# A change to a kernel

A Trainium2 kernel in raw Bass. Each change is traced through the code before it is run; then its result is given, and at the end why.

## The inputs

From the reference program:

~~~python
kernel_name = 'mk_xattn_ffn_d1_seqx_r4_b8bc81'
~~~

The reference program's inputs, by name, type and shape:

~~~text
x: float32 [8, 112, 1024]
ctx_4096: float32 [8, 375, 1024]
L0_xattn_Wq: float32 [1024, 4096]
L0_xattn_Wk: float32 [1024, 512]
L0_xattn_Wv: float32 [1024, 512]
L0_xattn_Wo: float32 [4096, 1024]
L0_ffn_gate_w: float32 [1024, 8]
L0_ffn_up_w: float32 [1024, 2048]
L0_ffn_down_w: float32 [2048, 1024]
L0_ffn_fc1_w: float32 [1024, 512]
L0_ffn_fc2_w: float32 [512, 1024]
L0_ffn_expert_w: float32 [512, 512]
L0_ffn_ln_gamma: float32 [1024]
L0_ffn_ln_beta: float32 [1024]
~~~

## The kernel

This version passes the check below. Parts that the changes do not touch are left out, as marked.

~~~python
from contextlib import ExitStack
import concourse.bass as bass
from concourse import mybir
F32 = mybir.dt.float32
F32R = mybir.dt.float32r
ALU = mybir.AluOpType
ACT = mybir.ActivationFunctionType
AX = mybir.AxisListType
P = 128
B, SQ, HID = 8, 112, 1024
SC = 375
NH, NKV, D = 32, 4, 128
G = NH // NKV
INT, LAT, NE = 2048, 512, 8
KEYS = SC + SQ
KP = 488
# ... lines 17 to 20 left out
ROWS = B * SQ
RT = ROWS // P
PARTS = ((0, 4 * P), (4 * P, ROWS))
HALF = ROWS // 2
NK = HID // P
# ... lines 26 to 28 left out
SLAB = NK * P
# ... lines 30 to 35 left out
P_WO = 0
N_WO_SLABS = 14
P_SEG2 = P_WO + (NKV - 1) * N_WO_SLABS
P_FC1 = P_SEG2 + NK
P_EXP = P_FC1 + LAT // P
P_FC2 = P_EXP + LAT // P // 2
P_FFN = P_FC2 + 4
N_POS = P_FFN
F_PAIRS = INT // (2 * P)
F_BLOCKS = ("A11", "S2", "A12", "S3", "S1", "A22", "S4")
F_TILES = {2: (0, 0), 4: (1, 1), 5: (1, 0), 6: (0, 1)}
# ... lines 47 to 52 left out
W_SUMS = ("T1", "T4", "T3", "T2")
# ... lines 54 to 57 left out
    return [min(max(r * P - b * SQ, 0), SQ) for r in (3, 6)]
def slab_ended(a):
    return PAIR_AT[a // 2] + 1 if a % 2 == 0 else PAIR_AT[a // 2 + 1]
ROW_SLABS = ((0, 0), (0, 1), (1, 0), (1, 1), (2, 0), (3, 0), (2, 1), (3, 1))
FC2_SLABS = ((0, 0), (1, 0), (0, 1), (1, 1))
def slot_of(p):
    return (p - P_SEG2) % 4
def row_products(what, p0):
    single = [(what, r, ROW_SLABS[a][1], (p0 + a,)) for a in range(4) for r in range(RT)]
    at = {(r, eh): (what + "_last", r, eh, (p0 + 4 + 2 * eh, p0 + 5 + 2 * eh)) for r in range(RT) for eh in range(2)}
    paired = [[at[0, 0], at[1, 0], at[0, 1], at[1, 1]]] + [[at[r, 0], at[r, 1]] for r in range(2, RT)]
    return single, paired
def both(what, r):
    return [(what, r, 0), (what, r, 1)]
# ... lines 72 to 80 left out
N_COMB = 7
LAST_QUAD = {3: (0, 1, 2), 4: (3, 4), 5: (5, 6)}
WO_SINGLE, WO_PAIRED = row_products("wo", P_SEG2)
SEG2 = WO_SINGLE + [g for j, tiles in enumerate(WO_PAIRED) for g in tiles + both("n", j)] + weave(
# ... lines 85 to 92 stand in the diff
    return {j: sorted(p for p in last if last[p] == j) for j in last.values()}
C_LAT = N_CTX * B
C_VL = C_LAT + 2 * NKV
# ... lines 96 to 102 stand in the diff
    for g in segment:
        out.append(out[-1] + (g[0] in WITH_HI))
    return out
H_SEG2 = hi_before(SEG2, C_WO)
def xattn_ffn(nc, x, ctxT, slabs, wkv, gate, gamma, beta, out):
    with ExitStack() as top:
        def sb(name, cols, dt=F32):
            return top.enter_context(nc.sbuf_tensor(name, [P, cols], dt))
        def sem(name):
            return top.enter_context(nc.semaphore(name))
        def sems(name, n):
            return [sem(f"{name}{j}") for j in range(n)]
        def dram(name, shape):
            return nc.dram_tensor(name, shape, F32).ap()
# ... lines 117 to 119 left out
        kl_d = dram("k_latents_scratch", (NKV, P, 2, ROWS))
        v_d = dram("v_scratch", (NKV, B, P, 8 * D))
        t_d = dram("output_weight_sums_scratch", (NKV - 1, 4, 2, P, 4, 2 * P))
        x2_d = dram("x2_beta_scratch", (ROWS, HID))
        with nc.sbuf_tensor("act_region", [P, 2 * 2 * NK * KP], F32R) as RA:
            pass
        RA_RAW = sb("act_region_unrounded", 2 * 2 * NK * KP)
# ... lines 127 to 135 stand in the diff
        RAW = sb("slab_raw", 2 * SLAB)
        with nc.sbuf_tensor("tile_region_rounded", [P, 4268], F32R) as FB_R:
            pass
        FB = sb("tile_region", 4268)
        YR = sb("y_region", B * HID)
        ident = sb("ident", P)
        gate_raw = sb("gate_raw", NK * NE)
        small = sb("small", 240)
        def part(t, at, n):
            return t[:, at:at + n]
        def f32(ap):
            return ap.bitcast(F32)
# ... lines 148 to 168 left out
        T_WORDS = 4 * HALF
# ... lines 170 to 177 left out
        X2_ALL = [part(RB, l * NK * ROWS, NK * ROWS).rearrange("p (k n) -> p k n", k=NK) for l in range(2)]
        X2 = [[t[:, :, first:end] for t in X2_ALL] for first, end in PARTS]
        def x2_block(kh, h):
            return [t[:, 4 * kh:4 * kh + 4, h * HALF:(h + 1) * HALF] for t in X2_ALL]
        F_WORDS = 4 * HALF
        F11, F21, F12, F22 = x2_block(0, 0), x2_block(1, 0), x2_block(0, 1), x2_block(1, 1)
        F_T2, F_T3, F_T4 = [[part(RA, (2 * i + l) * F_WORDS, F_WORDS).rearrange("p (k n) -> p k n", k=4) for l in range(2)]
                            for i in range(3)]
        F_ROWS = {"A11": F11, "S2": F_T2, "A12": F21, "S3": F_T3, "S1": F12, "A22": F_T4, "S4": F22}
        F_OUT = {"T2": F_T2, "T3": F_T3, "T1": F12, "T4": F_T4}
# ... lines 188 to 198 stand in the diff
        def s_block(i):
            return [part(RB, S_AT + (2 * i + l) * ROW_BLOCK, ROW_BLOCK).rearrange("p (k n) -> p k n", k=4) for l in range(2)]
        S1, S2, S3 = [s_block(i) for i in range(3)]
        S4 = A21
        S_END = S_AT + 6 * ROW_BLOCK
        assert S_END + SLAB <= SLOT_AT[0] + 2 * QC + 2 * KP
        ROW_OPERAND = {"A11": A11, "A12": A12, "A22": A22, "S1": S1, "S2": S2, "S3": S3, "S4": S4}
        WS = [[part(RC, (2 * s + l) * SLAB, SLAB) for l in range(2)] for s in range(2)]
        WS += [[part(RD, l * SLAB, SLAB) for l in range(2)], [part(RB, 2 * NK * ROWS + l * SLAB, SLAB) for l in range(2)]]
        WW = WS[0:3] + [[part(RB, S_END, SLAB), part(RA, 2 * NK * ROWS, SLAB)]]
# ... lines 209 to 217 left out
        T2, T3, T4 = [t_block(RB, i * 2 * T_WORDS) for i in range(3)]
        T1 = B12
# ... lines 220 to 245 left out
        Y = part(YR, 0, RT * HID).rearrange("p (r e) -> p r e", r=RT)
# ... lines 247 to 254 left out
        rw = small[:, 72:72 + RT]
        lg = small[:, 80:80 + RT * NE]
        top8 = small[:, 144:144 + RT * NE]
        bank = [top.enter_context(nc.psum_tensor(f"bank{j}", [P, 512], F32)) for j in range(8)]
        GB = [bank[7], bank[3], bank[4], bank[5]]
        SB, AV = bank[0:3], bank[5:7]
        order = [GB[j] for j in range(4)]
        LAST_USE = [j for j in range(4) if order[j] is not bank[5]]
        TB = [order[j] for j in LAST_USE]
        LAST_USE.append([j for j in range(4) if order[j] is bank[5]][0])
        RING = [0, 1, 2, 0, 1, 2, 0]
        FREED_BY = [0, 0, 0, 1, 2, 3, 4]
        UNIT_BANKS, LN_BANK = bank[0:7], bank[7]
# ... lines 268 to 281 stand in the diff
        s_sst = sems("weight_sums_stored", 2)
        s_wr = sems("weight_block_loaded", 7)
        s_sum = sems("weight_sums", 2)
# ... lines 285 to 324 left out
        s_mm = sem("group_done")
        s_hi = sem("hi_of_group")
        s_ev = sem("group_taken")
        s_up = sem("up_product_done")
        s_first_p = sem("first_up_product_copied")
        s_upc = sem("up_products_combined")
        s_sq = sem("hidden_block_squared")
        s_hhi = sem("hi_of_hidden_block")
        s_hlo = sem("lo_of_hidden_block")
        s_ur = {name: sem(f"up_block_{name}_loaded") for name in ("A11", "A12", "A21", "A22")}
        s_usum = sem("up_block_sums")
# ... lines 336 to 341 stand in the diff
        s_fthi = sem("hi_of_row_block_sum")
        s_ftlo = sem("lo_of_row_block_sum")
        s_relu = sem("relu_done")
# ... lines 345 to 405 left out
        def _(sp):
            def row_slab(first, kp, eh):
                return slabs[first + 4 * eh:first + 4 * eh + 4, :, 2 * P * kp:2 * P * (kp + 1)].rearrange("m p c -> p m c")
# ... lines 409 to 413 left out
            def slab_no(p):
                return T_WO + (NKV - 1) * NK + p - P_SEG2
            def fc2_slab(a):
                kp, eh = FC2_SLABS[a]
                at = 512 * eh + 2 * P * kp
                return slabs[slab_no(P_FC2):slab_no(P_FFN), :, at:at + 2 * P].rearrange("m p c -> p m c")
            def next_slab(p):
# ... lines 421 to 427 left out
                if p < P_SEG2 + NK:
                    sp.dma_start(rows, row_slab(slab_no(P_SEG2), *ROW_SLABS[p - P_SEG2])).then_inc(s_raw[p % 2], 16)
                    return
                if P_FC2 <= p < P_FFN:
                    sp.dma_start(RAWS[p % 2].rearrange("p (m c) -> p m c", m=4),
                                 fc2_slab(p - P_FC2)).then_inc(s_raw[p % 2], 16)
# ... lines 434 to 557 left out
            def load_y(j):
                r = Y_ORDER[j]
                sp.dma_start(Y[:, r, :], x[r * P:(r + 1) * P, :]).then_inc(s_y[j // 2], 16)
# ... lines 561 to 571 left out
            for n in range(1, NKV * B - 1):
# ... lines 573 to 578 left out
                if j == 0 and kv > 0:
                    sp.wait_ge(s_mm, C_WO + N_WO * (kv - 1) + PAIR_AT[6])
                load_qk((n + 1) // B, (n + 1) % B, n + 1, (n + 1) % 2)
                first = 1 if kv == 0 else 0
# ... lines 583 to 602 left out
                if sums and j == B - 1:
# ... lines 604 to 607 left out
                    if kv < NKV - 2:
                        sp.wait_ge(s_mm, C_WO + N_WO * kv + PAIR_AT[6])
# ... lines 610 to 618 left out
            for j, g in enumerate(SEG2):
                for p in ended.get(j, []):
                    next_slab(p + 6)
                if g[0] == "n" and g[2] == 1:
                    r = g[1]
                    sp.wait_ge(s_x2b, r + 1)
                    sp.dma_start(x2_d[r * P:(r + 1) * P, :], Y[:, r, :]).then_inc(s_x2st, 16)
            def load_x2(r):
                sp.dma_start(XB[r % 3], x2_d[r * P:(r + 1) * P, :]).then_inc(s_xin[r % 3], 16)
            def ffn_slab(j):
                return slabs[slab_no(P_FFN) + j]
            def load_up(p, name):
                m = 2 * p + int(name[1]) - 1
# ... lines 632 to 641 stand in the diff
            for p in range(F_PAIRS):
                more = p + 1 < F_PAIRS
# ... lines 644 to 650 stand in the diff
                        sp.wait_ge(s_ulo, 7 * p + n + 1)
                        load_up(p + 1, name)
# ... lines 653 to 659 stand in the diff
            for r in range(3):
                load_x2(r)
            for r in range(RT - 1):
                sp.wait_ge(s_o, r + 1)
                sp.dma_start(out[r * P:(r + 1) * P, :], Y[:, r, :]).then_inc(s_out, 16)
                if r + 3 < RT:
                    load_x2(r + 3)
            for eh in range(2):
                sp.wait_ge(s_oh, eh + 1)
                sp.dma_start(out[(RT - 1) * P:RT * P, cols_of(eh)], Y[:, RT - 1, cols_of(eh)]).then_inc(s_out, 16)
            sp.wait_ge(s_out, 16 * (RT + 1))
        @block.gpsimd
        def _(pool):
            pool.memset(f32(RD[:, 0:HALF]), 0.0).then_inc(s_warm, 1)
# ... lines 674 to 677 left out
            for n, (free, count) in enumerate([*((q, FREE) for q in (*s_qst, *s_kst, s_vst, s_comb, s_qlo)), (s_avl, 2)]):
                pool.memset(small[:, 212 + n:213 + n], 0.0).then_inc(free, count)
            def slab_lo(p, s, raw):
                pool.wait_ge(s_whi, p + 1)
                pool.tensor_tensor(WS[s][1], RAWS[raw], f32(WS[s][0]), ALU.subtract).then_inc(s_wlo, 1)
            def next_lo(p):
                if p < N_POS:
                    slab_lo(p, slot_of(p), p % 2)
# ... lines 686 to 691 left out
            pool.memset(f32(part(RC, 0, 6 * NKV * D)), 0.0).then_inc(s_pad, 1)
# ... lines 693 to 721 left out
            pool.wait_ge(s_mm, N_UNITS)
# ... lines 723 to 730 left out
            def p_normalise(n, first=0, end=QT):
                for i in range(first, end):
                    pool.wait_ge(s_rec, QT * n + i + 1)
                    pool.tensor_tensor(PR[i][:, 0:KEYS], PR[i][:, 0:KEYS], rrow[:, i:i + 1].broadcast_to([P, KEYS]),
                                       ALU.mult).then_inc(s_pn, 1)
# ... lines 736 to 753 left out
            def basis(i, eh, op):
                r = i if eh else 3 + i
                pool.tensor_tensor(Y[:, r, cols_of(eh)], Y[:, r, cols_of(eh)], Y[:, 3 + i, cols_of(1)], op).then_inc(s_basis, 1)
# ... lines 757 to 782 left out
            pool.wait_ge(s_mm, C_SEG2)
            pool.memset(f32(part(RA, 2 * NK * ROWS, NK * P)), 0.0).then_inc(s_gz, 1)
            pool.wait_ge(s_ev, C_SEG2)
            for i in range(1, B - 1):
                p_normalise((NKV - 1) * B + i + 1)
                basis((i - 1) // 2, (i - 1) % 2, ALU.add)
            for a in range(1, 4):
                next_lo(P_SEG2 + a)
            pool.wait_ge(s_misc, 32)
            ended = done_with(SEG2)
            for j, g in enumerate(SEG2):
                for p in ended.get(j, []):
                    next_lo(p + 4)
                if g[0] == "wo_last" and g[2] == 1:
                    r = g[1]
                    pool.wait_ge(s_xn, B + r + 1)
                    pool.tensor_tensor(Y[:, r, :], Y[:, r, :], BETA, ALU.add).then_inc(s_x2b, 1)
            def up_sum(step, p, out, a, b, op):
                if step == 1:
# ... lines 802 to 806 left out
            def up_lo(p, n):
                u = 7 * p + n
                pool.wait_ge(s_uhi, u + 1)
                pool.tensor_tensor(F_UNIT[u % 2][1], F_BLOCK[F_SRC[F_BLOCKS[n]]], f32(F_UNIT[u % 2][0]), ALU.subtract).then_inc(s_ulo, 1)
                if n in (0, 2):
# ... lines 812 to 838 stand in the diff
                pool.tensor_tensor(Y[:, r, :], Y[:, r, :], GAMMA, ALU.mult).then_inc(s_gm, 1)
                pool.wait_ge(s_gm, r + 1)
                pool.wait_ge(s_xin[r % 3], 16 * (r // 3 + 1))
                pool.tensor_tensor(Y[:, r, :], Y[:, r, :], XB[r % 3], ALU.add).then_inc(s_o, 1)
        @block.scalar
        def _(act):
            def slab_hi(p, s, raw, c):
                act.wait_ge(s_raw[raw], 8 * p + 16 - 8 * raw)
                act.wait_ge(s_mm, c)
                act.activation(WS[s][0], RAWS[raw], ACT.Copy).then_inc(s_whi, 1)
            def next_hi(p, c):
                if p < N_POS:
                    slab_hi(p, slot_of(p), p % 2, c)
            def hi(c, dst, src, scale=1.0):
                act.wait_ge(s_mm, c + 1)
                act.activation(dst, src, ACT.Copy, scale=scale).then_inc(s_hi, 1)
# ... lines 855 to 860 left out
            def piece_hi(k):
                act.wait_ge(s_piece[k % 3], 16 * (k // 3 + (k % 3 > 0)))
                act.activation(piece(k, 0), PRAW[k % 3], ACT.Copy).then_inc(s_phi, 1)
            for s in range(2):
                act.wait_ge(s_half[s], 16)
                act.activation(part(RB, 512 * s, 512), PRAW[0][:, 512 * s:512 * s + 512], ACT.Copy).then_inc(s_phi, 1)
                act.wait_ge(s_fhalf[s], 16)
                act.activation(HT[0][:, 0, s, 0:SC], CRAW[:, s, :], ACT.Copy).then_inc(s_fhi, 1)
            for k in range(1, 4):
                piece_hi(k)
                act.wait_ge(s_first[k], 16)
                act.activation(HT[0][:, 0, 2 * k:2 * k + 2, 0:SC], CRAW[:, 2 * k:2 * k + 2, :], ACT.Copy).then_inc(s_fhi, 1)
            for k in range(4, NK):
                piece_hi(k)
            def ctx_hi(b, j, freed):
                act.wait_ge(s_ctx, 16 * b)
                if freed is not None:
                    act.wait_ge(s_mm, freed)
                act.activation(HT[j][:, 0, :, 0:SC], CRAW, ACT.Copy).then_inc(s_chi, 1)
# ... lines 880 to 904 left out
            def row_sum_hi(t, raw, steps, units):
                act.wait_ge(s_tr, steps)
                act.wait_ge(s_mm, units)
                act.activation(t[0], raw, ACT.Copy).then_inc(s_thi, 1)
# ... lines 909 to 917 left out
            def block_hi(j, n):
                act.wait_ge(s_wr[n], 16 * (j + 1))
                act.activation(WB[n][0], WRAW[n], ACT.Copy).then_inc(s_bhi, 1)
# ... lines 921 to 957 left out
            def exp(n, i):
# ... lines 959 to 994 left out
            def q_quad(j, r, i, last=False):
                def next_hi(n):
                    act.wait_ge(s_q, N_Q * j + n + 1)
                    if not last:
                        block_hi(j + 1, n)
                    for t in LAST_QUAD.get(n, ()) if last else ():
                        if t == 0:
                            act.wait_ge(s_blo, N_Q * PAIRS)
                        exp(0, t)
                def queries_hi(n, gg, h, src):
                    act.activation(q_half(r, 0, gg, h), batches(src), ACT.Copy, scale=SCALE).then_inc(s_qhi, 1)
                act.wait_ge(s_q, N_Q * j + 1)
                act.wait_ge(s_qlo, FREE + 4 * j - 2)
                act.activation(P1C, GB[0][:, 0:HALF], ACT.Copy).then_inc(s_p1, 1)
# ... lines 1009 to 1031 left out
            def wo_hi(kv, a, done):
                raw, w = a % 2, WW[a % N_WO_SLABS % 4]
                act.wait_ge(s_raw[raw], 8 * (P_WO + N_WO_SLABS * kv + a) + 16 - 8 * raw)
                act.wait_ge(s_mm, done)
                if a == 2:
                    act.wait_ge(s_tst[0], 16 * 4 * (kv + 1))
                act.activation(w[0], RAWS[raw], ACT.Copy).then_inc(s_whi, 1)
            def sum_hi(kv, name, h, steps):
# ... lines 1040 to 1043 left out
                act.activation(x[0][:, 2 * h:2 * h + 2, :], S_RAW[name][h], ACT.Copy).then_inc(s_ahi, 1)
# ... lines 1045 to 1070 left out
            act.activation(GT[:, :, 0:NE], gate_raw[:, :].rearrange("p (k e) -> p k e", k=NK), ACT.Copy).then_inc(s_phi, 1)
            for a in range(1, 4):
                next_hi(P_SEG2 + a, C_SEG2)
            def row_block_hi(name, steps):
                act.wait_ge(s_fstep, steps)
                act.activation(F_OUT[name][0], F_RAW_OF[name], ACT.Copy).then_inc(s_fthi, 1)
            def up_hi(p, n):
                u, name = 7 * p + n, F_BLOCKS[n]
                if name[0] == "A":
                    act.wait_ge(s_ur[name], 16 * (p + 1))
                else:
                    act.wait_ge(s_usum, 4 * p + {"S1": 1, "S2": 2, "S4": 3, "S3": 4}[name])
                if u >= 2:
# ... lines 1084 to 1104 stand in the diff
                if what == "wo_last" and g[2] == 1:
                    sqrt_var(g[1], B + g[1])
                if what == "n":
                    rows_hi(g[1], g[2], c)
                if what in ("fc1", "exp"):
                    first, end = PARTS[g[2]]
                    hi(c, (MIXED if what == "exp" else LATENT)[g[2]][0][:, g[1], :], gb(c)[:, 0:end - first])
                if g[:3] != ("wo_last", RT - 1, 1):
                    for p in ended.get(j, []):
                        next_hi(p + 4, c + 1)
                if g == ("n", RT - 1, 1):
                    for p in (P_SEG2 + 6, P_SEG2 + 7):
                        next_hi(p + 4, c + 1)
                if g[:3] == ("exp", 3, 1):
                    row_block_hi("T2", 5)
                    row_block_hi("T3", 3)
                    row_block_hi("T1", 7)
# ... lines 1122 to 1147 stand in the diff
        @block.vector
        def _(dve):
            chain = [0]
            def link(ins):
# ... lines 1152 to 1154 left out
            def lo(c, h, dst, src, hi_of):
                dve.wait_ge(s_hi, h + 1)
                dve.tensor_tensor(dst, src, f32(hi_of), ALU.subtract).then_inc(s_ev, 1)
# ... lines 1158 to 1168 left out
            def normalise(r, n, dst, src, rows=P):
                reciprocal_sd(r, n, rows)
                dve.tensor_scalar(dst, src, mv[0:rows, r, 0:1], rs[0:rows, r:r + 1],
                                  ALU.subtract, ALU.mult).then_inc(s_xn, 1)
            link(dve.memset(small[:, 208:209], EPS))
            for s in range(2):
                dve.wait_ge(s_phi, s + 1)
                dve.tensor_tensor(part(RB, PIECE + 512 * s, 512), PRAW[0][:, 512 * s:512 * s + 512],
                                  f32(part(RB, 512 * s, 512)), ALU.subtract).then_inc(s_plo, 1)
# ... lines 1178 to 1269 left out
            def av_sums(n, b, a, steps=(0, 1, 2)):
                end1, end2 = block_parts(b)
                src = AV[a][:, 0:QH].rearrange("p (g n) -> p g n", g=4)
                at, heads = b * SQ, slice(4 * a, 4 * a + 4)
# ... lines 1274 to 1355 left out
            def output_products(kv):
                def sum_lo(name, h):
                    x = [t[:, 2 * h:2 * h + 2, :] for t in ROW_OPERAND[name]]
                    dve.wait_ge(s_ahi, 8 * kv + 2 * ROW_SUMS.index(name) + 2 - h)
# ... lines 1360 to 1370 left out
                def product_done(q, i):
                    dve.wait_ge(s_mm, C_WO + N_WO * kv + PAIR_AT[q] + i + 1)
                def add(r, eh, i, op=ALU.add):
                    return dve.tensor_tensor(Y[:, r, cols_of(eh)], Y[:, r, cols_of(eh)], GB[i][:, :], op)
                def take(q, i, *adds):
# ... lines 1376 to 1378 left out
                    ins.then_inc(s_ev, 1)
# ... lines 1380 to 1431 left out
            def half_stats(c, r, eh):
                dve.wait_ge(s_ev, c + 1)
# ... lines 1434 to 1440 left out
            def routing_weights(c):
                dve.tensor_copy(LG2, gb(c)[:, 0:RT * 2 * NE]).then_inc(s_ev, 1)
                dve.wait_ge(s_ev, c + 1)
                parts = LG2.rearrange("p (r e) -> p r e", r=RT)
                link(dve.tensor_tensor(lg.rearrange("p (r e) -> p r e", r=RT), parts[:, :, 0:NE], parts[:, :, NE:2 * NE], ALU.add))
                for r in range(RT):
                    ins = dve.max(top8[:, r * NE:(r + 1) * NE], lg[:, r * NE:(r + 1) * NE])
# ... lines 1448 to 1453 stand in the diff
                     (TB2, TA, f32(F11[0]), ALU.add), (TB2, TB2, f32(F11[1]), ALU.add),
# ... lines 1455 to 1462 stand in the diff
                    dve.tensor_tensor(F_OUT[step][1], F_RAW_OF[step], f32(F_OUT[step][0]), ALU.subtract).then_inc(s_ftlo, 1)
                    return
                if step == 3:
                    dve.wait_ge(s_x2b, RT)
                if step in (5, 7):
                    dve.wait_ge(s_ftlo, 2 if step == 5 else 1)
                if step:
                    dve.wait_ge(s_fstep, step)
                out_, a, b, op = STEPS[step]
                dve.tensor_tensor(out_, a, b, op).then_inc(s_fstep, 1)
            n_of = {g: C_SEG2 + j for j, g in enumerate(SEG2) if g[0] == "n"}
            for j, g in enumerate(SEG2):
                c, what = C_SEG2 + j, g[0]
                if what in ("wo", "wo_last"):
# ... lines 1477 to 1480 left out
                    if what == "wo_last":
                        rows_mean_var(c, r, g[2], B + r)
                        if g[2] == 1:
                            if r >= 2:
                                dve.wait_ge(s_mm, n_of["n", r - 2, 1] + 1)
# ... lines 1486 to 1488 left out
                elif what in ("fc1", "exp"):
                    h = g[2]
                    tiles = MIXED if what == "exp" else LATENT
                    lo(c, H_SEG2[j], tiles[h][1][:, g[1], :], gb(c)[:, 0:PARTS[h][1] - PARTS[h][0]], tiles[h][0][:, g[1], :])
                    for step in ROW_BLOCK_STEPS.get(g[0:3], ()):
                        row_block_step(step)
                elif what == "logit":
                    first, end = PARTS[g[1]]
                    dve.wait_ge(s_mm, c + 1)
                    dve.tensor_copy(LGT[0:2 * NE, first:end], gb(c)[0:2 * NE, 0:end - first]).then_inc(s_ev, 1)
                elif what == "logitT":
                    dve.wait_ge(s_mm, c + 1)
                    routing_weights(c)
                elif what == "fc2":
# ... lines 1503 to 1512 stand in the diff
                dve.wait_ge(s_mm, c + 1)
                dve.tensor_tensor(Y[:, r, cols_of(eh)], Y[:, r, cols_of(eh)], db(c)[:, :], ALU.add).then_inc(s_ev, 1)
            def up_combine(p, k, n, out_, a, op):
# ... lines 1516 to 1559 stand in the diff
                add_down(c, r, eh)
                rows_mean_var(c, r, eh, n)
                if eh == 1 and r < RT - 1:
                    normalise(r, n, Y[:, r, :], Y[:, r, :])
            r = RT - 1
            reciprocal_sd(r, B + RT + r)
            dve.wait_ge(s_gamma, 16)
            dve.wait_ge(s_xin[r % 3], 16 * (r // 3 + 1))
            for eh in range(2):
# ... lines 1569 to 1571 left out
                dve.scalar_tensor_tensor(out=half, in0=half, scalar=rs[:, r:r + 1], in1=XB[r % 3][:, cols_of(eh)],
                                         op0=ALU.mult, op1=ALU.add).then_inc(s_oh, 1)
        @block.tensor
        def _(pe):
            def bank_free(c):
                pe.wait_ge(s_ev, c - 3)
            def three(out_ap, w, a, first, last):
                pe.matmul(out_ap, w[0], a[0], start=first, stop=False)
                pe.matmul(out_ap, w[0], a[1], start=False, stop=False)
                return pe.matmul(out_ap, w[1], a[0], start=False, stop=last)
            def product(s, acts, h, k0, nk, w0, c, c_static):
# ... lines 1583 to 1587 left out
                last.then_inc(s_mm, 1)
            def of_parts(tiles):
                return lambda l, k, h: tiles[h][l][:, k, :]
            def row_product(c, c_static, slabs_of, acts, r):
# ... lines 1592 to 1597 left out
                last.then_inc(s_mm, 1)
            def rows_of_attention(l, k, r):
                return AT[l][:, k, r * P:(r + 1) * P]
            def rows_of_mixed(l, k, r):
                return MIXED[r // 4][l][:, k, r % 4 * P:(r % 4 + 1) * P]
            seen = [-1]
            def slab_split(p):
                if seen[0] < p:
                    seen[0] = p
                    pe.wait_ge(s_wlo, p + 1)
            def transposes(c, src):
# ... lines 1609 to 1611 left out
                last.then_inc(s_mm, 1)
# ... lines 1613 to 1642 left out
            for j in range(1, 4):
                pe.wait_ge(s_plo, j + 2)
                pe.wait_ge(s_flo, j + 2)
                for u in range(NKV):
                    ctx_step(u, 0, 2 * j)
                    last = ctx_step(u, 0, 2 * j + 1)
                    if j == 3:
                        last.then_inc(s_mm, 1)
# ... lines 1651 to 1791 left out
            def output_products(kv):
                c0, taken = C_WO + N_WO * kv, [0] * 4
                for q, (rows, w_name, ride) in enumerate(BLOCK_PAIRS):
                    if rows[0] == "S":
                        pe.wait_ge(s_alo, 8 * kv + 2 * ROW_SUMS.index(rows) + 2)
                    for kp in range(2):
# ... lines 1798 to 1800 left out
                        for i in PAIR_TILES[q]:
                            if kp == 0:
                                pe.wait_ge(s_ev, c0 + taken[i])
# ... lines 1804 to 1813 left out
                            if kp == 1:
                                last.then_inc(s_mm, 1)
# ... lines 1816 to 1839 left out
            for j, g in enumerate(SEG2):
                c, what = C_SEG2 + j, g[0]
# ... lines 1842 to 1850 left out
                elif what == "fc1":
                    pe.wait_ge(s_ev, ev_of["n", g[2]])
                    part_group(c, g, X2, 0, NK, 0)
                elif what == "logit":
                    h = g[1]
                    pe.wait_ge(s_gs, 1)
                    pe.wait_ge(s_ev, ev_of["n", h])
# ... lines 1858 to 1862 left out
                    last.then_inc(s_mm, 1)
                elif what == "logitT":
                    bank_free(c)
                    pe.wait_ge(s_ev, ev_of["logit", 1])
# ... lines 1867 to 1869 left out
                    last.then_inc(s_mm, 1)
                elif what == "exp":
                    pe.wait_ge(s_ev, ev_of["fc1", g[2]])
                    part_group(c, g, LATENT, 0, 4, 4 * (g[1] % 2))
                elif what == "fc2":
                    pe.wait_ge(s_ev, ev_of["exp", g[1] // 4])
                    rows_group(c, g, P_FC2, FC2_SLABS, rows_of_mixed, g[1])
                if what in ("fc1", "exp"):
                    ev_of[what, g[2]] = c + 1
                if what == "logit":
                    ev_of[what, g[1]] = c + 1
# ... lines 1881 to 1887 stand in the diff
                    pe.wait_ge(s_first_p, p + 1)
                if n in (5, 6):
                    pe.wait_ge(s_upc, 7 * p + n - 4)
                if p > 0 and n < 3:
# ... lines 1892 to 1917 stand in the diff
           L0_ffn_down_w, L0_ffn_fc1_w, L0_ffn_fc2_w, L0_ffn_expert_w, L0_ffn_ln_gamma, L0_ffn_ln_beta):
    import numpy as np
    import concourse.bacc as bacc
# ... lines 1921 to 1941 left out
    for name, a in laid.items():
        a = np.ascontiguousarray(a)
        arrays[f"in_{name}"] = a
        args.append(nc.dram_tensor(f"in_{name}", a.shape, mb.dt.from_np(a.dtype), kind="ExternalInput").ap())
    args.append(nc.dram_tensor("out", (ROWS, HID), mb.dt.float32, kind="ExternalOutput").ap())
# ... lines 1947 to 1949 left out
~~~

## The check

Each version is built for the chip and then run in the instruction-level simulator with its race detector on. The run must end, and the outputs must be finite and agree with the reference within bounds. A version can fail by a data race, a semaphore race, a deadlock, NaN or inf, wrong values, a read of memory that it has not written, or a refusal by the build. The simulator fills memory that was never written with NaN and refuses most reads of bytes that still belong to an earlier tile.

## Change 1, to the kernel above

~~~diff
--- before.py
+++ after.py
@@ -85,8 +85,15 @@
     [("fc1", m, 0, (P_FC1 + m,)) for m in range(4)], {0: both("n", RT - 1)}) + [
     ("fc1", m, 1, (P_FC1 + m,)) for m in range(4)] + [("logit", 0), ("logit", 1)] + weave(
     [("exp", m, h, (P_EXP + m // 2,)) for m in range(4) for h in range(2)], {0: [("logitT", 0)]}) + [
-    ("fc2", r, eh, (P_FC2 + 2 * eh, P_FC2 + 2 * eh + 1)) for eh in range(2) for r in range(RT)]
+    ("fc2", r, 0, (P_FC2, P_FC2 + 1)) for r in range(RT)]
 DOWN = [(r, eh) for eh in range(2) for r in range(RT)]
+DOWN_SLABS = [(p, eh) for p in range(F_PAIRS - 2) for eh in range(2)] + [(p, eh) for eh in range(2) for p in (F_PAIRS - 2, F_PAIRS - 1)]
+WEAVE = [[1] * 7, [0, 2, 2, 2, 2, 3, 3]] + [[2] * 7] * (F_PAIRS - 5) + [[2] * 7, [1] * 7, [1] * 7]
+WOVEN = []
+for counts in WEAVE[:F_PAIRS]:
+    for count in counts:
+        first = WOVEN[-1].stop if WOVEN else 0
+        WOVEN.append(range(first, first + count))
 DOWN_LAST = [(0, 0), (1, 0), (0, 1), (1, 1)] + [(r, eh) for r in range(2, RT) for eh in range(2)]
 def done_with(segment):
     last = {p: j for j, g in enumerate(segment) if len(g) == 4 for p in g[3]}
@@ -96,7 +103,12 @@
 C_WO = N_UNITS
 C_SEG2 = C_WO + (NKV - 1) * N_WO
 C_FFN = C_SEG2 + len(SEG2)
-C_LAST = C_FFN + (F_PAIRS - 2) * len(DOWN)
+C_DOWN = C_FFN + RT
+C_LAST = C_DOWN + (F_PAIRS - 2) * len(DOWN)
+assert WOVEN[-1].stop == C_LAST - C_FFN
+def woven(p, n):
+    return [(C_FFN + g, *((None, g, 1) if g < RT else ((g - RT) // len(DOWN), *DOWN[(g - RT) % len(DOWN)])))
+            for g in WOVEN[7 * p + n]]
 WITH_HI = ("n", "fc1", "exp")
 def hi_before(segment, start):
     out = [start]
@@ -127,9 +139,7 @@
         with nc.sbuf_tensor("mid_region", [P, 16384], F32R) as RB:
             pass
         RB_RAW = sb("mid_region_unrounded", 16384)
-        with nc.sbuf_tensor("slab_split", [P, 4 * SLAB], F32R) as RC:
-            pass
-        RC_RAW = sb("slab_split_unrounded", 4 * SLAB)
+        RC = sb("slab_split", 4 * SLAB, F32R)
         with nc.sbuf_tensor("small_region", [P, 2048], F32R) as RD:
             pass
         RD_RAW = sb("small_region_unrounded", 2048)
@@ -188,11 +198,10 @@
         F_RAW = [part(FB, i * F_WORDS, F_WORDS).rearrange("p (k n) -> p k n", k=4) for i in range(2)]
         F_RAW_OF = {"T2": F_RAW[1], "T3": F_RAW[0], "T1": F_RAW[0], "T4": F_RAW[1]}
         HID_T = [[part(t, at + l * 2 * ROWS, 2 * ROWS).rearrange("p (m n) -> p m n", m=2) for l in range(2)]
-                 for t, at in ((RA, 6 * F_WORDS), (RC, 0))]
+                 for t, at in ((RC, 0), (RA, 6 * F_WORDS), (RA, 0))]
         F_UNIT = [[part(RA, 2 * NK * ROWS + l * 512, 512) for l in range(2)], [part(RC, 4 * ROWS, 512), part(FB_R, 4 * ROWS, 512)]]
         F_FIRST, F_U = [part(YR, RT * HID + i * HALF, HALF) for i in range(2)]
-        F_TMP = [[part(t, i * HALF, HALF) for i in range(4)] for t in (RC_RAW, FB)]
-        DOWN_RAW = part(FB, 4 * HALF, SLAB)
+        F_U3, F_SUM, F_RELU, F_SQ = [part(FB, i * HALF, HALF) for i in range(4)]
         F_BLOCK = {f"A{i + 1}{j + 1}": part(RAW, (2 * i + j) * 512, 512) for i in range(2) for j in range(2)}
         F_SRC = {"A11": "A11", "S2": "A11", "A12": "A12", "S3": "A11", "S1": "A21", "A22": "A22", "S4": "A12"}
         S_AT = SLOT
@@ -268,14 +277,20 @@
         def gb(c):
             return GB[(c - C_SEG2) % 4]
         DB = [bank[j] for j in (0, 1, 2, 6)]
+        UB = [gb(C_FFN + n) for n in range(4)]
+        def hidden(p):
+            return HID_T[2 if p == F_PAIRS - 1 else p % 2]
         def db(c):
             return DB[(c - C_FFN) % 4]
         def down_slot(d):
-            if d < 2 * F_PAIRS - 2:
+            if d <= 2 * F_PAIRS - 4:
                 return WS[3 - d % 2]
-            return [part(RA, 2 * (d % 2) * F_WORDS + l * SLAB, SLAB) for l in range(2)]
+            region, at = ((RA, 2 * F_WORDS), (RA, 4 * F_WORDS), (RB, NK * ROWS + HID))[d - 2 * F_PAIRS + 3]
+            return [part(region, at + l * SLAB, SLAB) for l in range(2)]
+        def down_raw(d):
+            return part(RAW, SLAB, SLAB) if d == 2 * F_PAIRS - 2 else part(FB, 4 * HALF, SLAB)
         def down_done(p, j):
-            return C_FFN + len(DOWN) * p + j
+            return C_DOWN + len(DOWN) * p + j
         s_x = sem("x_loaded")
         s_raw = sems("slab_loaded", 2)
         s_rawq = sems("query_slabs_loaded", 2)
@@ -336,6 +351,7 @@
         s_uhi = sem("hi_of_up_block")
         s_ulo = sem("lo_of_up_block")
         s_draw = sem("down_slab_loaded")
+        s_draw14 = sem("down_slab_in_block_buffer_loaded")
         s_dhi = sem("hi_of_down_slab")
         s_dlo = sem("lo_of_down_slab")
         s_fstep = sem("steps_of_row_block_sums")
@@ -632,10 +648,14 @@
                 at = (int(name[2]) - 1) * 512
                 sp.dma_start(F_BLOCK[name], ffn_slab(m + m // NK * NK)[:, at:at + 512]).then_inc(s_ur[name], 16)
             def load_down(d):
-                p, eh = d // 2, d % 2
-                sp.wait_ge(s_dlo, d)
-                sp.dma_start(DOWN_RAW.rearrange("p (m c) -> p m c", m=4),
-                             row_slab(slab_no(P_FFN) + NK + p // 4 * 2 * NK, p % 4, eh)).then_inc(s_draw, 16)
+                p, eh = DOWN_SLABS[d]
+                if d == 2 * F_PAIRS - 2:
+                    sp.wait_ge(s_ulo, 7 * (F_PAIRS - 1) + 6)
+                else:
+                    sp.wait_ge(s_dlo, d if d < 2 * F_PAIRS - 2 else d - 1)
+                sp.dma_start(down_raw(d).rearrange("p (m c) -> p m c", m=4),
+                             row_slab(slab_no(P_FFN) + NK + p // 4 * 2 * NK, p % 4, eh)
+                             ).then_inc(s_draw14 if d == 2 * F_PAIRS - 2 else s_draw, 16)
             sp.wait_ge(s_wlo, P_FFN)
             for name in ("A11", "A21", "A22", "A12"):
                 load_up(0, name)
@@ -644,7 +664,7 @@
                 if more:
                     sp.wait_ge(s_ulo, 7 * p + 4)
                     load_up(p + 1, "A11")
-                if p > 0:
+                if more and p > 0:
                     load_down(2 * p)
                 if more:
                     for n, name in ((4, "A21"), (5, "A22"), (6, "A12")):
@@ -653,7 +673,10 @@
                 if p == 0:
                     sp.wait_ge(s_ftlo, 4)
                     load_down(0)
-                load_down(2 * p + 1)
+                if more:
+                    load_down(2 * p + 1)
+            for d in (2 * F_PAIRS - 2, 2 * F_PAIRS - 1):
+                load_down(d)
             sp.wait_ge(s_x2st, 16 * RT)
             sp.wait_ge(s_up, 7 * (F_PAIRS - 1) + 5)
             sp.dma_start(GAMMA, gamma.partition_broadcast(P)).then_inc(s_gamma, 16)
@@ -812,27 +835,29 @@
                     pool.wait_ge(s_ulo, u + 1)
             def down_lo(d):
                 pool.wait_ge(s_dhi, d + 1)
-                pool.tensor_tensor(down_slot(d)[1], DOWN_RAW, f32(down_slot(d)[0]), ALU.subtract).then_inc(s_dlo, 1)
+                pool.tensor_tensor(down_slot(d)[1], down_raw(d), f32(down_slot(d)[0]), ALU.subtract).then_inc(s_dlo, 1)
             for p in range(F_PAIRS):
-                last = p == F_PAIRS - 1
                 up_sum(1, p, "A21", "A21", "A22", ALU.add)
                 up_lo(p, 0)
                 up_sum(2, p, "A11", "A21", "A11", ALU.subtract)
                 up_lo(p, 1)
+                if p == 1:
+                    down_lo(0)
                 up_lo(p, 2)
                 up_sum(3, p, "A12", "A12", "A11", ALU.subtract)
                 up_sum(4, p, "A11", "A22", "A11", ALU.subtract)
                 up_lo(p, 3)
-                if p > 0:
+                if 0 < p < F_PAIRS - 1:
                     down_lo(2 * p - 1)
+                if p == F_PAIRS - 1:
+                    down_lo(2 * F_PAIRS - 4)
                 up_lo(p, 4)
-                if last:
-                    down_lo(2 * p)
                 up_lo(p, 5)
                 up_lo(p, 6)
-                if not last:
+                if 0 < p < F_PAIRS - 2:
                     down_lo(2 * p)
-            down_lo(2 * F_PAIRS - 1)
+            for d in range(2 * F_PAIRS - 3, 2 * F_PAIRS):
+                down_lo(d)
             pool.wait_ge(s_gamma, 16)
             for r in range(RT - 1):
                 pool.wait_ge(s_xn, B + RT + r + 1)
@@ -1084,21 +1109,27 @@
                     act.wait_ge(s_up, u - 1)
                 act.activation(F_UNIT[u % 2][0], F_BLOCK[F_SRC[name]], ACT.Copy).then_inc(s_uhi, 1)
             def down_hi(d, freed=None):
-                act.wait_ge(s_draw, 16 * (d + 1))
+                if d == 2 * F_PAIRS - 2:
+                    act.wait_ge(s_draw14, 16)
+                else:
+                    act.wait_ge(s_draw, 16 * (d + 1 - (d == 2 * F_PAIRS - 1)))
                 if freed is not None:
                     act.wait_ge(s_mm, freed)
-                act.activation(down_slot(d)[0], DOWN_RAW, ACT.Copy).then_inc(s_dhi, 1)
+                act.activation(down_slot(d)[0], down_raw(d), ACT.Copy).then_inc(s_dhi, 1)
             def hidden_hi(p, n, i):
                 m, h = F_TILES[n]
-                src_, relu, sq = (F_FIRST, *F_TMP[p > 0][2:4]) if n == 2 else F_TMP[p > 0][1:4]
+                if p == 0 and i == 0:
+                    act.wait_ge(s_ftlo, 3)
                 act.wait_ge(s_upc, 7 * p + {2: 2, 4: 4, 5: 6, 6: 7}[n])
                 if p > 0 or i > 0:
                     act.wait_ge(s_sq, 4 * p + i)
-                act.activation(relu, src_, ACT.Relu).then_inc(s_relu, 1)
+                act.activation(F_RELU, F_FIRST if n == 2 else F_SUM, ACT.Relu).then_inc(s_relu, 1)
                 act.wait_ge(s_sq, 4 * p + i + 1)
-                if p >= 2:
+                if p == 1:
+                    act.wait_ge(s_mm, C_DOWN)
+                elif 2 <= p < F_PAIRS - 1:
                     act.wait_ge(s_mm, down_done(p - 2, len(DOWN)))
-                act.activation(HID_T[p % 2][0][:, m, h * HALF:(h + 1) * HALF], sq, ACT.Copy).then_inc(s_hhi, 1)
+                act.activation(hidden(p)[0][:, m, h * HALF:(h + 1) * HALF], F_SQ, ACT.Copy).then_inc(s_hhi, 1)
             ended = done_with(SEG2)
             for j, g in enumerate(SEG2):
                 c, what = C_SEG2 + j, g[0]
@@ -1122,26 +1153,32 @@
                     up_hi(0, 0)
             act.wait_ge(s_mm, C_FFN)
             up_hi(0, 1)
-            row_block_hi("T4", 9)
             for p in range(F_PAIRS):
                 last = p == F_PAIRS - 1
                 for n in range(7):
                     if n == 0:
                         act.wait_ge(s_up, 7 * p + 1)
-                        act.activation(F_FIRST, GB[0][:, 0:HALF], ACT.Copy).then_inc(s_first_p, 1)
+                        act.activation(F_FIRST, UB[0][:, 0:HALF], ACT.Copy).then_inc(s_first_p, 1)
+                    if n == 0 and p == 1:
+                        down_hi(0, C_DOWN)
                     if n < 5 or not last:
                         up_hi(p + (n >= 5), (n + 2) % 7)
                     if n in F_TILES:
                         hidden_hi(p, n, list(F_TILES).index(n))
-                    if n == 1 and p > 0:
-                        down_hi(2 * p - 1, down_done(p - 1, 0) if p > 1 else None)
-                    if n == 2 and last:
-                        act.wait_ge(s_up, 7 * p + 2)
-                        down_hi(2 * p)
-                    if n == 4 and not last:
-                        down_hi(2 * p, down_done(p - 1, RT) if p > 0 else None)
-            act.wait_ge(s_up, 7 * F_PAIRS - 3)
-            down_hi(2 * F_PAIRS - 1)
+                    if n == 3 and p == 0:
+                        act.wait_ge(s_mm, C_FFN + 4)
+                        row_block_hi("T4", 9)
+                    if n == 1 and 0 < p < F_PAIRS - 1:
+                        down_hi(2 * p - 1, down_done(p - 1, 0))
+                    if n == 1 and last:
+                        down_hi(2 * F_PAIRS - 4, down_done(F_PAIRS - 3, RT))
+                    if n == 4 and 0 < p < F_PAIRS - 2:
+                        down_hi(2 * p, down_done(p - 1, RT))
+                    if n == 4 and last:
+                        down_hi(2 * F_PAIRS - 3)
+            act.wait_ge(s_up, 7 * F_PAIRS - 1)
+            for d in (2 * F_PAIRS - 2, 2 * F_PAIRS - 1):
+                down_hi(d)
             for r, eh in DOWN_LAST:
                 if eh == 1:
                     sqrt_var(r, B + RT + r)
@@ -1448,6 +1485,11 @@
                 link(ins)
                 best = top8.rearrange("p (r e) -> p r e", e=NE)
                 link(dve.tensor_tensor(rw.rearrange("p (r e) -> p r e", e=1), best[:, :, 0:1], best[:, :, 1:2], ALU.add))
+            def routed_rows(c, src_, r, eh):
+                dve.wait_ge(s_mm, c + 1)
+                dve.tensor_scalar(Y[:, r, :].rearrange("p (m j c) -> p m j c", m=4, j=2)[:, :, eh, :],
+                                  src_[:, :].rearrange("p (m c) -> p m c", m=4), rw[:, r:r + 1], None,
+                                  ALU.mult).then_inc(s_ev, 1)
             TA, TB2 = F_RAW
             STEPS = [(TA, f32(F22[0]), f32(F12[0]), ALU.subtract), (TA, TA, f32(F22[1]), ALU.add),
                      (TA, TA, f32(F12[1]), ALU.subtract),
@@ -1455,8 +1497,8 @@
                      (TA, f32(F22[0]), TB2, ALU.subtract), (TA, TA, f32(F22[1]), ALU.add),
                      (TB2, TB2, f32(F21[0]), ALU.subtract), (TB2, TB2, f32(F21[1]), ALU.subtract)]
             ROW_BLOCK_STEPS = {("fc1", 1, 0): (0,), ("fc1", 2, 0): (1,), ("fc1", 3, 0): (2,), ("exp", 1, 0): (3,), ("exp", 2, 0): (4,),
-                               ("fc2", 0, 0): ("T2",), ("fc2", 1, 0): ("T3",), ("fc2", 2, 0): (5,), ("fc2", 4, 0): (6,),
-                               ("fc2", 5, 0): ("T1",), ("fc2", 6, 0): (7,), ("fc2", 1, 1): (8,)}
+                               ("fc2", 0, 0): ("T2",), ("fc2", 1, 0): ("T3",), ("fc2", 2, 0): (5,), ("fc2", 3, 0): (6,),
+                               ("fc2", 4, 0): ("T1",), ("fc2", 5, 0): (7,), ("fc2", 6, 0): (8,)}
             def row_block_step(step):
                 if step in F_OUT:
                     dve.wait_ge(s_fthi, F_SUMS.index(step) + 1)
@@ -1503,10 +1545,7 @@
                     r, eh = g[1], g[2]
                     if r == eh == 0:
                         dve.wait_ge(s_x2st, 16 * RT)
-                    dve.wait_ge(s_mm, c + 1)
-                    dve.tensor_scalar(Y[:, r, :].rearrange("p (m j c) -> p m j c", m=4, j=2)[:, :, eh, :],
-                                      gb(c)[:, :].rearrange("p (m c) -> p m c", m=4), rw[:, r:r + 1], None,
-                                      ALU.mult).then_inc(s_ev, 1)
+                    routed_rows(c, gb(c), r, eh)
                     for step in ROW_BLOCK_STEPS.get(g[0:3], ()):
                         row_block_step(step)
             def add_down(c, r, eh):
@@ -1516,44 +1555,47 @@
                 dve.wait_ge(s_up, 7 * p + n + 1)
                 if p > 0 or k > 1:
                     dve.wait_ge(s_upc, 7 * p + k - 1)
-                dve.tensor_tensor(out_, a, GB[n % 4][:, 0:HALF], op).then_inc(s_upc, 1)
+                dve.tensor_tensor(out_, a, UB[n % 4][:, 0:HALF], op).then_inc(s_upc, 1)
             def hidden_square(p, n, i):
-                src_, relu, sq = (F_FIRST, *F_TMP[p > 0][2:4]) if n == 2 else F_TMP[p > 0][1:4]
                 dve.wait_ge(s_relu, 4 * p + i + 1)
                 if p > 0 or i > 0:
                     dve.wait_ge(s_hlo, 4 * p + i)
-                dve.scalar_tensor_tensor(out=sq, in0=src_, scalar=0.0, in1=relu, op0=ALU.max, op1=ALU.mult).then_inc(s_sq, 1)
+                dve.scalar_tensor_tensor(out=F_SQ, in0=F_FIRST if n == 2 else F_SUM, scalar=0.0, in1=F_RELU, op0=ALU.max,
+                                         op1=ALU.mult).then_inc(s_sq, 1)
             def hidden_lo(p, n, i):
                 m, h = F_TILES[n]
-                x = [t[:, m, h * HALF:(h + 1) * HALF] for t in HID_T[p % 2]]
+                x = [t[:, m, h * HALF:(h + 1) * HALF] for t in hidden(p)]
                 dve.wait_ge(s_hhi, 4 * p + i + 1)
-                dve.tensor_tensor(x[1], F_TMP[p > 0][3], f32(x[0]), ALU.subtract).then_inc(s_hlo, 1)
+                dve.tensor_tensor(x[1], F_SQ, f32(x[0]), ALU.subtract).then_inc(s_hlo, 1)
             for p in range(F_PAIRS):
-                U3_, OUT_ = F_TMP[p > 0][0:2]
                 for n in range(7):
                     if n == 1:
                         dve.wait_ge(s_first_p, p + 1)
                         up_combine(p, 1, n, F_U, F_FIRST, ALU.add)
-                        if p == 0:
-                            row_block_step("T4")
                     if n == 2:
                         up_combine(p, 2, n, F_FIRST, F_FIRST, ALU.add)
                     if n == 3:
-                        up_combine(p, 3, n, U3_, F_U, ALU.add)
+                        up_combine(p, 3, n, F_U3, F_U, ALU.add)
                     if n == 4:
-                        up_combine(p, 4, n, OUT_, U3_, ALU.add)
+                        up_combine(p, 4, n, F_SUM, F_U3, ALU.add)
                         up_combine(p, 5, n, F_U, F_U, ALU.add)
                     if n >= 5:
                         dve.wait_ge(s_sq, 4 * p + n - 3)
                     if n == 5:
-                        up_combine(p, 6, n, OUT_, U3_, ALU.subtract)
+                        up_combine(p, 6, n, F_SUM, F_U3, ALU.subtract)
                     if n == 6:
-                        up_combine(p, 7, n, OUT_, F_U, ALU.add)
-                    for i in range(2):
-                        if 1 <= p < F_PAIRS - 1:
-                            j = 2 * n + i
-                            add_down(C_FFN + len(DOWN) * (p - 1) + j, *DOWN[j])
-                        if n in F_TILES:
+                        up_combine(p, 7, n, F_SUM, F_U, ALU.add)
+                    if n == 4 and p == 0:
+                        row_block_step("T4")
+                    groups = woven(p, n)
+                    for i in range(max(len(groups), 2)):
+                        if i < len(groups):
+                            c, q, r, eh = groups[i]
+                            if q is None:
+                                routed_rows(c, db(c), r, eh)
+                            else:
+                                add_down(c, r, eh)
+                        if n in F_TILES and i < 2:
                             (hidden_square, hidden_lo)[i](p, n, list(F_TILES).index(n))
             for j, (r, eh) in enumerate(DOWN_LAST):
                 c, n = C_LAST + j, B + RT + r
@@ -1881,7 +1923,7 @@
             def up_product(p, n):
                 u, name = 7 * p + n, F_BLOCKS[n]
                 if p == 0 and n < 4:
-                    pe.wait_ge(s_ev, max(c for c in range(C_SEG2, C_FFN) if (c - C_SEG2) % 4 == n) + 1)
+                    pe.wait_ge(s_ev, C_FFN + n - 3)
                 if p == 0 and n in (1, 3, 4, 5):
                     pe.wait_ge(s_ftlo, {1: 1, 3: 2, 4: 3, 5: 4}[n])
                 if n == 4:
@@ -1892,26 +1934,39 @@
                     pe.wait_ge(s_upc, 7 * (p - 1) + 5 + n)
                 pe.wait_ge(s_ulo, u + 1)
                 for k in range(4):
-                    last = three(GB[n % 4][:, 0:HALF], [F_UNIT[u % 2][l][:, k * P:(k + 1) * P] for l in range(2)],
+                    last = three(UB[n % 4][:, 0:HALF], [F_UNIT[u % 2][l][:, k * P:(k + 1) * P] for l in range(2)],
                                  [F_ROWS[name][l][:, k, :] for l in range(2)], k == 0, k == 3)
                 last.then_inc(s_up, 1)
             def down_product(c, r, eh, pairs):
                 if c >= C_FFN + 4:
                     bank_free(c)
                 for p in pairs:
+                    d = DOWN_SLABS.index((p, eh))
                     pe.wait_ge(s_hlo, 4 * p + (3 if r < 3 else 4))
-                    pe.wait_ge(s_dlo, 2 * p + eh + 1)
-                    w = [t.rearrange("p (m k c) -> p m k c", m=4, k=2) for t in down_slot(2 * p + eh)]
+                    pe.wait_ge(s_dlo, d + 1)
+                    w = [t.rearrange("p (m k c) -> p m k c", m=4, k=2) for t in down_slot(d)]
                     for k in range(2):
-                        last = three(db(c)[:, :], [HID_T[p % 2][l][:, k, r * P:(r + 1) * P] for l in range(2)],
+                        last = three(db(c)[:, :], [hidden(p)[l][:, k, r * P:(r + 1) * P] for l in range(2)],
                                      [w[l][:, :, k, :] for l in range(2)], p == pairs[0] and k == 0, p == pairs[-1] and k == 1)
+                last.then_inc(s_mm, 1)
+            def routed_product(c, r):
+                if c >= C_FFN + 4:
+                    bank_free(c)
+                slab_split(P_FC2 + 3)
+                for a in range(2):
+                    w = [t.rearrange("p (m k c) -> p m k c", m=4, k=2) for t in WS[slot_of(P_FC2 + 2 + a)]]
+                    for k in range(2):
+                        last = three(db(c)[:, :], [rows_of_mixed(l, 2 * a + k, r) for l in range(2)],
+                                     [w[l][:, :, k, :] for l in range(2)], a == k == 0, a == k == 1)
                 last.then_inc(s_mm, 1)
             for p in range(F_PAIRS):
                 for n in range(7):
                     up_product(p, n)
-                    if 1 <= p < F_PAIRS - 1:
-                        for j in (2 * n, 2 * n + 1):
-                            down_product(C_FFN + len(DOWN) * (p - 1) + j, *DOWN[j], (p - 1,))
+                    for c, q, r, eh in woven(p, n):
+                        if q is None:
+                            routed_product(c, r)
+                        else:
+                            down_product(c, r, eh, (q,))
             for j, (r, eh) in enumerate(DOWN_LAST):
                 down_product(C_LAST + j, r, eh, (F_PAIRS - 2, F_PAIRS - 1))
 def kernel(x, ctx_4096, L0_xattn_Wq, L0_xattn_Wk, L0_xattn_Wv, L0_xattn_Wo, L0_ffn_gate_w, L0_ffn_up_w,
~~~

### Trace

1. Hunks in order.
- SEG2 keeps only fc2 groups with eh = 0. DOWN_SLABS, WEAVE and WOVEN are new.
- C_DOWN = C_FFN + RT, C_LAST moves, and `woven` is new.
- RC becomes one F32R tensor and RC_RAW goes.
- HID_T gets three places. F_TMP becomes four tiles in FB.
- UB, `hidden`, `down_slot`, `down_raw` and s_draw14 are new or changed.
- Sync: `load_down` takes DOWN_SLABS order and new waits.
- GpSimd: the `down_lo` calls move.
- ScalarE: `down_hi`, `hidden_hi` and T4 placement and waits change.
- VectorE: `routed_rows`, step placement and woven groups change.
- TensorE: `routed_product` is added, up products use UB, and down products follow `woven`.

2. Counts. ROWS = 896, RT = 7, HALF = 448, SLAB = 1024, F_PAIRS = 2048/256 = 8. WEAVE has 1+1+3+3 = 8 rows. Their sums are 7, 14, 14·3, 14, 7, 7, in total 91. C_LAST − C_FFN = 7 + 6·14 = 91. The assert holds, and pair 0 carries exactly the seven routed groups, one behind each up product.

3. Banks. Up products use the four GB banks 7, 3, 4, 5 through UB. Routed and down products use DB banks 0, 1, 2, 6. These sets are disjoint. `up_product(0, n)` waits s_ev ≥ C_FFN + n − 3, which is the last SEG2 group on the bank gb(C_FFN + n): group C_FFN + n − 4 needs the count C_FFN + n − 3. That agrees. Routed groups C_FFN+4 to C_FFN+6 use `bank_free`, with s_ev ≥ c − 3, four groups back on the same DB bank. Closed.

4. Does the vector queue or the scalar queue block on T4? ScalarE reaches `act.wait_ge(s_mm, C_FFN + 4)` at p = 0, n = 3, after `up_hi(0, 5)`. TensorE needs units 0 to 3 and routed groups 0 to 3 for that, all supplied earlier. VectorE takes T4 at n = 4 before group C_FFN+4. TensorE's group C_FFN+4 needs only s_ev ≥ C_FFN+1, and up product 5 needs s_ftlo ≥ 4, which T4 gives. No cycle appears here.

5. FB. F_U3, F_SUM, F_RELU and F_SQ are FB 0..1792, the words of TA = F_RAW[0]. The first relu waits `s_ftlo, 3`, by which T1's raw sum in F_RAW[0] has been split. DVE's own write of F_U3 follows in its queue, behind `up_combine`'s wait for s_upc ≥ 2, which comes after that split. `down_raw` is FB 1792..2816, under TB2, and `load_down(0)` waits s_ftlo ≥ 4. Those bytes are free.

6. Where do the routed slabs lie? `routed_product` reads `WS[slot_of(P_FC2 + 2 + a)]`. P_FC2 − P_SEG2 = 8 + 4 + 2 = 14, so a = 0 gives 16 % 4 = slot 0 and a = 1 gives 17 % 4 = slot 1. `WS = [[part(RC, (2 * s + l) * SLAB, SLAB) ...` puts slot 0 at RC 0..1024 (hi) and 1024..2048 (lo), and slot 1 at RC 2048..3072 and 3072..4096. FC2_SLABS[2] and [3] are (0,1) and (1,1), so these are indeed the eh = 1 slabs. They fill all of RC, and with this change they stay live until s_mm reaches C_FFN + 7 = C_DOWN.

7. Who else writes RC in pair 0? `F_UNIT[1][0]` is `part(RC, 4 * ROWS, 512)`, RC 3584..4096. That is the second half of slot 1's lo slab. ScalarE writes it in `up_hi(0, 1)`, behind `act.wait_ge(s_mm, C_FFN)`. In the old version C_FFN came after all fourteen fc2 groups, so the slab was dead by then. Now C_FFN covers only the seven eh = 0 groups, and none of the routed ones.

8. Is there another guard on that write? In `up_hi`, A-type blocks wait on s_ur and S-type blocks on s_usum. The s_up wait is taken only for `u >= 2`, and u is 1 here. None of these follows a routed product. On TensorE the order is up_product(0,0), then routed_product(C_FFN, 0), then up_product(0,1). The routed product needs slab_split, and reads m = 2 and 3 of w[1] from RC 3584..4096 at k = 0 and 1. Its increment is C_FFN + 1, and ScalarE does not wait for it. ScalarE's write and TensorE's read are unordered. The Trainium skill's architecture page says the engines run in parallel and are tied only by semaphores, so nothing else orders this pair.

9. What happens to the later rows? up_product(0,1) waits s_ulo ≥ 2, which needs s_uhi ≥ 2, so the overwrite is finished before routed rows 1 to 6 start. Those rows read up-projection values as the lo half of the fc2 slab in half of its columns. For this one write, that of `up_hi(0, 1)`, they are ordered, and wrong.

10. The hidden tiles. `hidden(0)` is HID_T[0] = RC 0..3584, with hi at 0..1792 and lo at 1792..3584. `hidden_hi(0, 2, 0)` writes RC 0..448. Its waits are s_ftlo ≥ 3, s_upc ≥ 2, and s_sq ≥ 1. Only `p == 1` waits C_DOWN, and the branch for 2 ≤ p leaves 0 out as well. VectorE's first square at n = 2 comes in its group loop after groups[0], `routed_rows` of C_FFN+2, which itself waits s_mm ≥ C_FFN + 3. So routed groups 0 to 2 are ordered before it. Group C_FFN+3 and those behind it read WS[0][0] = RC 0..1024 with no order against this write. TensorE's up_product(0,3) need not wait for hidden_hi. A second unordered pair is found, and VectorE's `hidden_lo` into RC 1792 and beyond is a third of the same kind.

11. Remaining places, briefly. `down_slot(0)` is WS[3] and `down_slot(1)` WS[2], the eh = 0 slabs, dead by C_FFN. `load_down(14)` waits on all units up to index 5 of the last pair and goes to its own semaphore s_draw14, so its count cannot be mixed with s_draw. s_draw for d = 15 expects 16·15, matching fifteen loads. RC in F32R is written by rounding copies as before. The users of RC in left-out lines are not judged.

12. Weighing. The build meets nothing illegal in the printed lines and no deadlock is seen. The routed slabs occupy RC while up_hi(0,1) and hidden(0) write it. The first overlap, RC 3584..4096 against routed group C_FFN, has no wait between its two sides on any schedule. It also leads to wrong numbers afterwards, but a race detector meets the unordered access earlier. The forecast is a data race on RC at the start of pair 0.

Verdict before the run: it fails with a data race (chance of passing: 4 in 100).

### Result

The version failed with a data race.

~~~text
RaceCondition: Single-core race (core 0)
READ(slab_split) without proper synchronization with prior op WRITE(slab_split) which is Activation instruction #972, but this READ is only synchronized with Activation instructions through #971.
Prior Instruction I-4343 : ACT Activation wait:S[up_block_sums]>=2 out=[dt.float32r@slab_split_set+3584:[[4096, 128], [1, 512]]] in=[dt.float32@slab_raw_set:[[2048, 128], [1, 512]], 0, 1, 0] func=ActivationFunctionType.Copy  update:S[hi_of_up_block]++1
Current Instruction I-11771 :  PE Matmult out=[dt.float32@bank0_set:[[512, 128], [1, 512]]] in=[dt.float32r@slab_split_set+3072:[[4096, 128], [256, 4], [1, 128]], dt.float32r@act_region_set+8192:[[15616, 128], [1, 128]]] start_tensor_calc=False stop_tensor_calc=False tile_size=(128, 128) tile_position=(0, 0) 
~~~

## Trying a fix

Step 8 found it: instruction #972 is up_hi(0, 1) writing slab_split 3584, and the bank0 matmul is routed row 0 reading slot 1's lo half from 3072. The routed slabs must leave RC for slots 2 and 3, which nothing printed rewrites before C_DOWN; that also cures step 10.

~~~diff
--- before.py
+++ after.py
@@ -60,5 +60,5 @@
     return PAIR_AT[a // 2] + 1 if a % 2 == 0 else PAIR_AT[a // 2 + 1]
 ROW_SLABS = ((0, 0), (0, 1), (1, 0), (1, 1), (2, 0), (3, 0), (2, 1), (3, 1))
-FC2_SLABS = ((0, 0), (1, 0), (0, 1), (1, 1))
+FC2_SLABS = ((0, 1), (1, 1), (0, 0), (1, 0))
 def slot_of(p):
     return (p - P_SEG2) % 4
@@ -86,5 +86,5 @@
     ("fc1", m, 1, (P_FC1 + m,)) for m in range(4)] + [("logit", 0), ("logit", 1)] + weave(
     [("exp", m, h, (P_EXP + m // 2,)) for m in range(4) for h in range(2)], {0: [("logitT", 0)]}) + [
-    ("fc2", r, 0, (P_FC2, P_FC2 + 1)) for r in range(RT)]
+    ("fc2", r, 0, (P_FC2 + 2, P_FC2 + 3)) for r in range(RT)]
 DOWN = [(r, eh) for eh in range(2) for r in range(RT)]
 DOWN_SLABS = [(p, eh) for p in range(F_PAIRS - 2) for eh in range(2)] + [(p, eh) for eh in range(2) for p in (F_PAIRS - 2, F_PAIRS - 1)]
@@ -1955,5 +1955,5 @@
                 slab_split(P_FC2 + 3)
                 for a in range(2):
-                    w = [t.rearrange("p (m k c) -> p m k c", m=4, k=2) for t in WS[slot_of(P_FC2 + 2 + a)]]
+                    w = [t.rearrange("p (m k c) -> p m k c", m=4, k=2) for t in WS[slot_of(P_FC2 + a)]]
                     for k in range(2):
                         last = three(db(c)[:, :], [rows_of_mixed(l, 2 * a + k, r) for l in range(2)],
~~~

The eh = 0 slabs now fill RC and die at C_FFN, before up_hi(0, 1) and hidden(0) write there. The eh = 1 slabs lie in WS[2] and WS[3], whose next writers, down_hi(0) and down_hi(1), both wait for C_DOWN. Group and load counts stay. The risks are the left-out body of rows_group, which likely takes its slabs from g[3], and a fault elsewhere that the race hid. Chance of passing: 84 in 100.

The patched version passed the check.

The run confirms the move of the routed slabs out of RC, as far as the simulator shows; the patched version was not run on a chip. It cures the fault and keeps all seven routed groups in pair 0. It gives up an overlap: the fc2 groups left in `SEG2` now need the last two slabs split, and no longer just the first two. That `rows_group` takes its slabs from `g[3]` was a guess at left-out lines.

## Why change 1 failed

A slab may stay in RC only until the count that the region's next writers wait for. ScalarE writes `F_UNIT[1][0]` in `up_hi(0, 1)`, and the highest count of groups waited for in front of it is that of `act.wait_ge(s_mm, C_FFN)`. Before the change, that count came after all fourteen fc2 groups.

A chip would give wrong results too (not run): by the code, routed rows 1 to 6 always read the overwritten slab, and for row 0 the Trainium skill's architecture page calls unsynchronised access a real hazard.

The trace in hindsight. The forecast was right; steps 6 to 8 decided it.

Step 10 is false in part: "Group C_FFN+3 and those behind it" have "no order against this write". Only C_FFN+3 and C_FFN+4 are unordered. C_FFN+5 and C_FFN+6 follow `up_product(0, 5)`, which needs s_ulo ≥ 6 and so `up_hi(0, 5)`, queued on ScalarE after `hidden_hi(0, 2, 0)`. Those two read overwritten bytes in order.

The message settles the unit 1 overlap; the hidden-tile races were not reported. The patched version lacks them, since its routed slabs are outside RC. Step 11 leaves RC users in left-out lines unjudged.

To carry over. When groups are moved past a count that other engines wait on, list every access guarded by that count and check its columns against what the moved groups still read or write, including slots that alias scratch tiles.
